# A change to a kernel

A Trainium2 kernel in raw Bass. Each change is traced through the code before it is run; then its result is given, and at the end why.

## The inputs

The reference program's inputs, by name, type and shape:

~~~text
x: float32 [50000, 128]
src: int32 [12500]
dst: int32 [12500]
edge_attr_128: float32 [12500, 128]
edge_attr_20: float32 [12500, 20]
edge_weight: float32 [12500]
L0_gnn_bn_weight: float32 [128]
L0_gnn_bn_bias: float32 [128]
L0_gnn_bn_mean: float32 [128]
L0_gnn_bn_var: float32 [128]
L0_gnn_t: float32 []
L0_gnn_W1: float32 [128, 256]
L0_gnn_b1: float32 [256]
L0_gnn_ln_weight: float32 [256]
L0_gnn_ln_bias: float32 [256]
L0_gnn_W2: float32 [256, 128]
L0_gnn_b2: float32 [128]
L1_gnn_w1: float32 [128, 128]
L1_gnn_b1: float32 [128]
L1_gnn_w2: float32 [128, 128]
L1_gnn_b2: float32 [128]
L1_gnn_gamma: float32 [128]
L1_gnn_beta: float32 [128]
L2_gnn_W_in2f: float32 [128, 128]
L2_gnn_W_f1: float32 [20, 128]
L2_gnn_b_f1: float32 [128]
L2_gnn_W_f2: float32 [128, 128]
L2_gnn_b_f2: float32 [128]
L2_gnn_W_o1: float32 [128, 128]
L2_gnn_b_o1: float32 [128]
L2_gnn_W_o2: float32 [128, 128]
L2_gnn_b_o2: float32 [128]
L3_gnn_W1l: float32 [128, 128]
L3_gnn_b1l: float32 [128]
L3_gnn_W1r: float32 [128, 128]
L3_gnn_W2l: float32 [128, 128]
L3_gnn_b2l: float32 [128]
L3_gnn_W2r: float32 [128, 128]
~~~

## The kernel

This version passes the check below. Parts that the changes do not touch are left out, as marked.

~~~python
import concourse.bass as bass
import numpy as np
from concourse import mybir
from contextlib import ExitStack
F32, BF16, I32 = mybir.dt.float32, mybir.dt.bfloat16, mybir.dt.int32
ALU, ACT, AX = mybir.AluOpType, mybir.ActivationFunctionType, mybir.AxisListType
N, E, D, RBF = 50000, 12500, 128, 20
P, R = 125, 4
G = P * R
NG, EG = N // G, E // G
SPLIT = 112
U = 4
EPS = 1e-5
NOWHERE = 100000
# ... lines 15 to 25 left out
class At:
    def __init__(self, k, c):
        self.k, self.c = k, c
        self.slot = c % U
# ... lines 30 to 37 left out
def wait(eng, sem, at, per=1, late=0, base=0):
# ... lines 39 to 43 left out
def wait_slot(eng, sems, at, per=16, late=0):
# ... lines 45 to 58 left out
def rows(table, at, base=0):
    ap = table[bass.ds(at.n * G + base, G), :] if not at.fixed() else table[at.n * G + base:at.n * G + base + G, :]
# ... lines 61 to 67 left out
    def sem(self, name):
        self.taken.append(self.nc.alloc_semaphore(name=name))
        return self.taken[-1]
# ... lines 71 to 76 left out
def sem_list(K, name, n=U):
    return [K.sem(f"{name}{i}") for i in range(n)]
def setup(nc, K, I):
    def keep(name, shape, dt=F32):
        return K.ctx.enter_context(nc.sbuf_tensor(name, shape, dt))
    def sem(name):
        return K.sem(name)
    K.ident = keep("ident", [128, 128])
    K.eps, K.one, K.tiny = keep("eps", [128, 1]), keep("one", [128, 1]), keep("tiny", [128, 1])
    K.bn_sum, K.fold, K.bs, K.bo = keep("bn_sum", [128, 2]), keep("fold", [128, 8]), keep("bs", [128, 1]), keep("bo", [128, 1])
    K.last = keep("last", [P, EG, R])
    K.spc, K.alone = keep("spc", [128, 128]), keep("alone", [128, 128])
    K.ones3 = keep("ones3", [128, 128], BF16)
    K.ones_all = K.ones3
    K.col = {n: i for i, n in enumerate(COLS)}
    K.cols = keep("cols", [128, len(COLS)])
    K.mats = keep("mats", [128, 1920])
    K.W1c, K.W2 = K.mats[:, 0:256], K.mats[:, 256:512].rearrange("p (h n) -> p h n", h=2)
    K.wi = {n: i for i, n in enumerate(WEIGHTS)}
    K.bo2_rows = K.mats[:, 1792:1920]
    K.wf1 = keep("wf1", [RBF, 128])
    K.bias, K.bias_y = keep("bias", [128, 384], BF16), keep("bias_y", [128, 512], BF16)
    K.bias_s, K.bias_u = keep("bias_s", [128, 512], BF16), keep("bias_u", [128, 512], BF16)
    K.twice, K.cm = keep("twice", [128, 128]), keep("cm", [128, 128])
    K.same = keep("same", [128, E + 1], BF16)
    K.half, K.ob = keep("half", [128, 1]), keep("ob", [128, 1])
# ... lines 103 to 109 stand in the diff
        def tmp(name, shape, dt=F32):
            return ctx.enter_context(nc.sbuf_tensor(name, shape, dt))
        rows_ = tmp("brows", [128, 384])
        part = [tmp(f"bpart{i}", [128, 384], BF16) for i in range(3)]
        rest = [tmp(f"brest{i}", [128, 384]) for i in range(2)]
        mean, mean2 = tmp("mean_w", [128, 2]), tmp("mean_w2", [128, 4])
        fl, fl2 = tmp("fl", [P, EG, R]), tmp("fl2", [P, EG, R])
        doubled, centred = sem("doubled"), sem("centred")
        cols_in, mats_in, rows_in, idx_in, f1_in = sem("cols_in"), sem("mats_in"), sem("rows_in"), sem("idx_in"), sem("f1_in")
        consts, made, sq, split, wide, slots = sem("consts"), sem("made"), sem("sq"), sem("split"), sem("wide"), sem("slots")
        with nc.Block() as block:
# ... lines 121 to 147 left out
            def _(pool):
# ... lines 149 to 153 left out
                nc.gpsimd.iota(K.slot[:, :, :], pattern=[[G, EG], [1, R]], base=N, channel_multiplier=R).then_inc(slots, 1)
# ... lines 155 to 157 left out
            def _(dve):
                chain = [0]
                def link(ins):
                    chain[0] += 1
                    ins.then_inc(made, 1)
                    dve.wait_ge(made, chain[0])
# ... lines 164 to 166 left out
                for a, b in ((0, 256), (256, 384)):
                    link(nc.vector.reduce_sum(mean[:, 0:1], rows_[:, a:b], AX.X))
# ... lines 169 to 186 left out
                link(nc.vector.reduce_sum(mean[:, 0:1], K.W1c, AX.X))
                link(nc.vector.tensor_scalar(mean[:, 1:2], mean[:, 0:1], 1.0 / 256, None, ALU.mult))
                link(nc.vector.tensor_scalar(K.W1c, K.W1c, mean[:, 1:2], None, ALU.subtract))
                link(nc.vector.reduce_sum(mean2[:, 0:2], K.W2, AX.X))
                link(nc.vector.tensor_scalar(mean2[:, 2:4], mean2[:, 0:2], 1.0 / 128, None, ALU.mult))
                for h in range(2):
                    link(nc.vector.tensor_scalar(K.W2[:, h, :], K.W2[:, h, :], mean2[:, 2 + h:3 + h], None, ALU.subtract))
                dve.wait_ge(sq, 2)
                link(nc.vector.tensor_tensor(K.c("s0"), K.c("tmp"), K.c("bn_weight"), ALU.mult))
                link(nc.vector.tensor_tensor(K.c("o0"), K.c("s0"), K.c("bn_mean"), ALU.mult))
                link(nc.vector.tensor_tensor(K.c("o0"), K.c("bn_bias"), K.c("o0"), ALU.subtract))
                dve.wait_ge(centred, 1)
# ... lines 199 to 204 stand in the diff
                link(nc.vector.tensor_scalar(fl2[:, :, :], fl[:, :, :], float(NOWHERE), None, ALU.mult))
                link(nc.vector.tensor_tensor(K.to_d[:, :, :], K.dst, fl2[:, :, :], ALU.add))
def scatter_rows(nc, pool, table, idx, data, sem, limit):
    for g in range(EG):
        for r in range(R):
            pool.indirect_dma_start(out=table, out_offset=bass.IndirectOffsetOnAxis(ap=idx[:, g, r:r + 1], axis=0),
                                    in_=data(g, r), in_offset=None, bounds_check=limit,
                                    oob_is_err=False).then_inc(sem, 16)
def gather_rows(nc, pool, data, table, idx, sem, before=lambda g: None):
    for g in range(EG):
        before(g)
        for r in range(R):
            pool.indirect_dma_start(out=data(g, r), out_offset=None, in_=table,
                                    in_offset=bass.IndirectOffsetOnAxis(ap=idx[:, g, r:r + 1], axis=0)).then_inc(sem(g), 16)
# ... lines 219 to 224 left out
def past(eng, sem, t, per=1):
    if t >= 0:
        eng.wait_ge(sem, (t + 1) * per)
# ... lines 228 to 242 left out
class Deferred:
    def __init__(self, nc, K, ctx):
        self.nc, self.K, self.count = nc, K, 0
        self.made, self.rows_in = K.sem("df_made"), K.sem("df_rows")
        self.rows, self.rest = [ctx.enter_context(nc.sbuf_tensor(f"df_{n}", [128, 2 * D], F32)) for n in ("rows", "rest")]
        self.part = [ctx.enter_context(nc.sbuf_tensor(f"df_part{i}", [128, 2 * D], BF16)) for i in range(3)]
        self.mean = ctx.enter_context(nc.sbuf_tensor("df_mean", [128, 2], F32))
    def load(self, sp):
        sp.dma_start(self.rows[:, :], self.K.I["brows"][:, 384:640]).then_inc(self.rows_in, 16)
    def link(self, dve, ins):
        self.count += 1
        ins.then_inc(self.made, 1)
        dve.wait_ge(self.made, self.count)
    def centre(self, dve, block):
        nc, mean = self.nc, self.mean
        self.link(dve, nc.vector.reduce_sum(mean[:, 0:1], block, AX.X))
        self.link(dve, nc.vector.tensor_scalar(mean[:, 1:2], mean[:, 0:1], 1.0 / 128, None, ALU.mult))
        self.link(dve, nc.vector.tensor_scalar(block, block, mean[:, 1:2], None, ALU.subtract))
    def on_vector(self, dve, n):
        nc, K, rows, rest, part = self.nc, self.K, self.rows, self.rest, self.part
# ... lines 263 to 268 left out
        elif n == 2:
            dve.wait_ge(self.rows_in, 16)
            self.centre(dve, rows[:, 0:D])
            self.centre(dve, rows[:, D:2 * D])
            self.link(dve, nc.vector.tensor_scalar(K.cm[:, :], K.ident[:, :], 1.0, -1.0 / 128, ALU.mult, ALU.add))
        elif n == 3:
            self.link(dve, nc.vector.tensor_copy(part[0][:, :], rows[:, :]))
            self.link(dve, nc.vector.tensor_tensor(rest[:, :], rows[:, :], part[0][:, :], ALU.subtract))
            self.link(dve, nc.vector.tensor_copy(part[1][:, :], rest[:, :]))
            self.link(dve, nc.vector.tensor_tensor(rows[:, :], rest[:, :], part[1][:, :], ALU.subtract))
            self.link(dve, nc.vector.tensor_copy(part[2][:, :], rows[:, :]))
# ... lines 280 to 286 left out
def gen_all(nc, K, out):
    ctx = ExitStack()
    def sb(n, shape, dt=F32, k=2):
        return [ctx.enter_context(nc.sbuf_tensor(f"g_{n}{i}", shape, dt)) for i in range(k)]
    def sem(n):
        return K.sem(f"g_{n}")
# ... lines 293 to 297 left out
    NX = 8
# ... lines 299 to 304 left out
    with ctx:
        X = sb("x", [128, G], k=NX)
# ... lines 307 to 311 left out
        node = sb("node", [P, N // P], I32, k=1)[0]
        pen = sb("pen", [128, E], BF16, k=1)[0]
        dT = sb("dT", [128, CH + 1], I32)
        XS, XD, AT = sb("xs", [P, R, D], k=3), sb("xd", [P, R, D], k=3), sb("at", [128, G], k=3)
# ... lines 316 to 323 left out
        xsT, hn, xdT, xdc, m2, ms, lg, mx0, mx, c1, d1, d2, ex, me, den, num, lden, inv, ag, ha, same, pens = [sem(n) for n in (
            "xsT", "hn", "xdT", "xdc", "m2", "ms", "lg", "mx0", "mx", "c1", "d1", "d2", "ex", "me", "den", "num", "lden", "inv",
            "ag", "ha", "same", "pens")]
        df = Deferred(nc, K, ctx)
        shifted = sem("shifted")
        noded, map_init, map_set, map_got = [sem(n) for n in ("noded", "map_init", "map_set", "map_got")]
        with nc.Block() as block:
            @block.gpsimd
            def _(pool):
                nc.gpsimd.iota(node[:, :], pattern=[[1, N // P]], base=0, channel_multiplier=N // P).then_inc(noded, 1)
                for g in range(EG):
                    past(pool, xsT, g - 3)
                    for r in range(R):
                        pool.indirect_dma_start(out=XS[g % 3][:, r, :], out_offset=None, in_=K.I["x"],
                                                in_offset=bass.IndirectOffsetOnAxis(ap=K.src[:, g, r:r + 1], axis=0)).then_inc(xs_in[g % 3], 16)
                    past(pool, xdT, g - 3)
                    for r in range(R):
                        pool.indirect_dma_start(out=XD[g % 3][:, r, :], out_offset=None, in_=K.I["x"],
                                                in_offset=bass.IndirectOffsetOnAxis(ap=K.dst[:, g, r:r + 1], axis=0)).then_inc(xd_in[g % 3], 16)
# ... lines 343 to 346 left out
                    for h in range(2 * g, min(2 * g + 2, EG)):
                        for r in range(R):
                            pool.indirect_dma_start(out=K.M, out_offset=bass.IndirectOffsetOnAxis(ap=K.to_d[:, h, r:r + 1], axis=0),
                                                    in_=K.slot[:, h, r:r + 1], in_offset=None, bounds_check=N - 1,
                                                    oob_is_err=False).then_inc(map_set, 16)
                    for h in range(max(0, 2 * g - 26), EG if g == EG - 1 else max(0, 2 * g - 24)):
                        for r in range(R):
                            pool.indirect_dma_start(out=K.from_[:, h, r:r + 1], out_offset=None, in_=K.M,
                                                    in_offset=bass.IndirectOffsetOnAxis(ap=K.src[:, h, r:r + 1], axis=0)).then_inc(map_got, 16)
                pool.wait_ge(map_got, 16 * EG * R)
            @block.sync
            def _(sp):
                def load(q, t):
                    past(sp, o, q - NX)
                    sp.dma_start(X[q % NX][:, :], K.I["xT"][128 * t:128 * t + 128, :]).then_inc(x_in[q % NX], 16)
# ... lines 362 to 364 left out
                def store(q):
                    kind, t = seq[q]
                    base = G * t + (N if kind == "edge" else 0)
# ... lines 368 to 370 left out
                def clear(q):
                    kind, t = seq[q]
                    move(sp, slots_of(K.acc, t, N if kind == "edge" else 0), zero[:, :], cleared)
# ... lines 374 to 383 left out
                df.load(sp)
# ... lines 385 to 389 left out
                move(sp, slots_of(K.acc, EG, N), zero[:, :], cleared)
# ... lines 391 to 395 left out
            def _(pe):
                def first(q, b):
# ... lines 398 to 415 left out
                def second(q):
                    past(pe, x1, q - 2)
                    for j in range(R):
                        nc.tensor.matmul(pO[q % 2][0:P, D * j:D * j + D], X[q % NX][:, P * j:P * j + P], K.twice[:, :], start=j == 0, stop=False)
# ... lines 420 to 431 left out
                def turn_xd(q, g):
                    past_slot(pe, xd_in, g, 64)
                    bank_free(("xd", g))
                    for j in range(R):
                        m = nc.tensor.transpose(pE[:, P * j:P * j + P], XD[g % 3][:, j, :], K.ident[0:P, 0:P])
                    m.then_inc(xdT, 1)
                uses = []
                walk(seq, [(-1, "edge", lambda q, g: uses.append(("xd", g))), (-8, "edge", lambda q, g: uses.append(("xs", g)))])
# ... lines 440 to 444 left out
                walk(seq, [(1, "all", lambda q: first(q, 0)), (-1, "edge", turn_xd), (1, "all", lambda q: first(q, 1)), (2, "all", turn_z),
                           (3, "all", second), (-8, "edge", turn_xs)])
            @block.scalar
            def _(act):
                def hidden(q):
# ... lines 450 to 455 left out
                    nc.scalar.activation(HT[q % 2][:, :], X[q % NX][:, :], ACT.Relu, bias=K.ob[:, :], scale=K.c("s0")).then_inc(hid, 1)
# ... lines 457 to 492 left out
                def own(q, g):
                    past(act, xdT, g)
                    past(act, o, q - NX)
                    nc.scalar.activation(X[q % NX][:, :], pE[:, 0:G], ACT.Identity, bias=K.half[:, :]).then_inc(xdc, 1)
# ... lines 497 to 515 left out
            def _(dve):
                def reduce(q):
                    past(dve, sq, 2 * q + 1)
                    past(dve, ls, q - 2)
                    nc.vector.reduce_sum(SS[q % 2][:, :], SQ[q % 2][:, :, :], AX.X).then_inc(red, 1)
# ... lines 521 to 526 left out
                def reduce_o(q):
                    past(dve, sqo, q)
                    past(dve, lo, q - 2)
                    nc.vector.reduce_sum(SO[q % 2][:, :], SQO[q % 2][:, :, :], AX.X).then_inc(so, 1)
# ... lines 531 to 535 left out
                def shift(q, t):
                    dve.wait_ge(x_in[q % NX], landed[q])
                    nc.vector.tensor_scalar(X[q % NX][:, :], X[q % NX][:, :], K.half[:, :], None, ALU.add).then_inc(shifted, 1)
# ... lines 539 to 605 left out
                walk(seq, [(0, "all", lambda q: df.on_vector(dve, q)), (-5, "edge", maximum), (1, "all", reduce), (-4, "edge", fall), (4, "all", reduce_o), (-1, "edge", share),
# ... lines 607 to 609 left out
class Prepared:
    def __init__(self, nc, K, bank, ctx):
        self.nc, self.K, self.bank = nc, K, bank
        self.made, self.told = K.sem("pr_made"), K.sem("pr_told")
        self.count = 0
    def link(self, dve, ins):
        self.count += 1
        ins.then_inc(self.made, 1)
        dve.wait_ge(self.made, self.count)
    def on_tensor(self, pe, n):
        nc, K, bank = self.nc, self.K, self.bank
# ... lines 621 to 627 left out
        nc, K, bank = self.nc, self.K, self.bank
# ... lines 629 to 637 left out
def gin(nc, K):
# ... lines 639 to 647 left out
    ctx = ExitStack()
    with ctx:
        def sb(n, shape, dt=F32, k=2):
            return [ctx.enter_context(nc.sbuf_tensor(f"gin_{n}{i}", shape, dt)) for i in range(k)]
        def sem(n):
            return K.sem(f"gin_{n}")
        X, HR = sb("x", [P, 2 * R, D], k=4), sb("hr", [P, 2 * R, D], k=3)
        XE, HE, XS = sb("xe", [P, R, D]), sb("he", [P, R, D]), sb("xs", [P, R, D], k=4)
        XT, UT, SUM = sb("xT", [128, G]), sb("uT", [128, G]), sb("sum", [128, G])
        SU = sb("su", [128, NQ], k=1)[0]
        QR, ACC, QD = sb("qr", [P, R * D]), sb("acc", [P, R * D]), sb("qd", [P, D], k=1)[0]
        map_, mask, neg = sb("map", [NG, G], I32, k=1)[0], sb("mask", [128, G], BF16, k=1)[0], sb("neg", [128, 128], BF16, k=1)[0]
        now, before = sb("now", [EG, G], I32, k=1)[0], sb("before", [EG, G], I32, k=1)[0]
# ... lines 661 to 663 left out
        xin, ein, got, kept, stored, stored_e = [sem_list(K, f"gin_{n}", k) for n, k in (
            ("xin", 4), ("ein", 2), ("got", 4), ("kept", 4), ("stored", 3), ("stored_e", 2))]
        xT, xs, sT, scan, u, ut, sq, acc, zeroed, hp, hr, masked, small_in, placed, made, turned, inv, totals = [sem(n) for n in (
            "xT", "xs", "sT", "scan", "u", "ut", "sq", "acc", "zeroed", "hp", "hr", "masked", "small_in", "placed", "made", "turned", "inv", "totals")]
        pr = Prepared(nc, K, pR[2], ctx)
        def rows_of(q):
            kind, t = seq[q]
            return X[t // 2 % 4][:, t % 2 * R:t % 2 * R + R, :] if kind == "node" else XE[t % 2][:, :, :]
# ... lines 672 to 674 left out
        with nc.Block() as block:
            @block.gpsimd
            def _(pool):
                nc.gpsimd.iota(place[:, :], pattern=[[1, G]], base=1, channel_multiplier=G,
                               allow_small_or_imprecise_dtypes=True).then_inc(placed, 1)
                for g in range(EG):
                    past(pool, sT, g - 4)
                    past_slot(pool, kept, g - 4, 32)
                    for r in range(R):
                        pool.indirect_dma_start(out=XS[g % 4][:, r, :], out_offset=None, in_=K.x1,
                                                in_offset=bass.IndirectOffsetOnAxis(ap=K.from_[:, g, r:r + 1], axis=0)).then_inc(got[g % 4], 16)
            @block.sync
            def _(sp):
                def load(q):
                    kind, t = seq[q]
                    if kind == "node":
                        if t % 2 == 0:
                            if t >= 8:
                                past(sp, xT, node_at[t - 7])
                            move(sp, halves(X[t // 2 % 4]), pair_of(K.x1, t // 2), xin[t // 2 % 4])
                    else:
                        if t >= 2:
                            past(sp, xT, dst_at[t - 2])
                        move(sp, flat(XE[t % 2]), slots_of(K.x1, t, N), ein[t % 2])
                def keep(q):
                    kind, g = seq[q]
                    if kind == "dst":
                        past_slot(sp, got, g, 16 * R)
                        move(sp, slots_of(K.xs1, g), flat(XS[g % 4]), kept[g % 4])
                def store(q):
                    kind, t = seq[q]
                    past(sp, hr, q)
                    if kind == "dst":
                        move(sp, slots_of(K.h, t, N), flat(HE[t % 2]), stored_e[t % 2])
# ... lines 709 to 713 left out
                for i in range(-6, NQ + 4):
                    if 0 <= i + 6 < NQ:
                        load(i + 6)
                    if 0 <= i < NQ:
                        keep(i)
# ... lines 719 to 731 left out
            def _(pe):
                def turn_s(q):
                    kind, g = seq[q]
                    if kind == "dst":
                        past_slot(pe, got, g, 16 * R)
# ... lines 737 to 751 left out
                def first(q):
# ... lines 753 to 776 left out
                for i in range(NQ + 2):
# ... lines 778 to 785 left out
                    if 0 <= i - 1 < NQ:
                        first(i - 1)
# ... lines 788 to 792 left out
            def _(act):
# ... lines 794 to 798 left out
                def square(q):
                    past(act, hp, q)
                    past(act, acc, q - 2)
# ... lines 802 to 813 left out
            def _(dve):
# ... lines 815 to 830 left out
                def add(q):
                    past(dve, sq, q)
                    past(dve, acc, q - 2)
                    past(dve, zeroed, 1)
                    nc.vector.tensor_tensor(ACC[q % 2][:, :], ACC[q % 2][:, :], QR[q % 2][:, :], ALU.add).then_inc(acc, 1)
                chain = [0]
                def link(ins):
                    chain[0] += 1
                    ins.then_inc(made, 1)
                    dve.wait_ge(made, chain[0])
# ... lines 841 to 865 left out
                nc.vector.tensor_scalar(mask[0:NG, :].rearrange("t (r p) -> t r p", r=R), map_[:, :].rearrange("t (p r) -> t r p", r=R),
                                        N - 0.5, None, ALU.is_gt).then_inc(masked, 1)
# ... lines 868 to 879 left out
                nc.vector.reduce_sum(K.bn_sum[:, 0:1], SU[:, :], AX.X).then_inc(totals, 1)
                past(dve, acc, NQ - 1)
                nc.vector.tensor_tensor(ACC[0][:, :], ACC[0][:, :], ACC[1][:, :], ALU.add).then_inc(totals, 1)
                past(dve, totals, 1)
                nc.vector.reduce_sum(QD[:, :], ACC[0][:, :].rearrange("p (r d) -> p d r", r=R), AX.X).then_inc(totals, 1)
# ... lines 885 to 887 left out
class Fold:
    def __init__(self, nc, K, pm, pa):
        self.nc, self.K, self.pm, self.pa = nc, K, pm, pa
        self.made, self.sq, self.e, self.ln, self.pc, self.hm = [K.sem(f"bn_{n}") for n in ("made", "sq", "e", "ln", "pc", "hm")]
        self.c = [K.fold[:, i:i + 1] for i in range(8)]
    def on_vector(self, dve):
        nc, K, c, n = self.nc, self.K, self.c, 1.0 / N
        chain = [0]
        def link(ins):
            chain[0] += 1
            ins.then_inc(self.made, 1)
            dve.wait_ge(self.made, chain[0])
# ... lines 900 to 917 left out
        nc, K, c = self.nc, self.K, self.c
# ... lines 919 to 928 left out
        nc, K = self.nc, self.K
# ... lines 930 to 932 left out
class Scaled:
    def __init__(self, nc, K, name, ctx, width=D):
        self.nc, self.K, self.width = nc, K, width
        self.sq_rows = ctx.enter_context(nc.sbuf_tensor(f"{name}_sq", [P, R, width], F32))
        self.s, self.l, self.r = [[ctx.enter_context(nc.sbuf_tensor(f"{name}_{n}{i}", [P, R], F32)) for i in range(2)] for n in "slr"]
# ... lines 938 to 942 left out
    def reduce(self, dve, k):
        past(dve, self.squared, k)
        past(dve, self.logged, k - 2)
        self.nc.vector.reduce_sum(self.s[k % 2][:, :], self.sq_rows[:, :, :], AX.X).then_inc(self.summed, 1)
# ... lines 947 to 967 left out
class Pairs:
    def __init__(self, nc, K, name, ctx):
        self.nc, self.K = nc, K
        self.sq_rows = ctx.enter_context(nc.sbuf_tensor(f"{name}_sq", [P, 2 * R, D], F32))
        self.s, self.l, self.r = [[ctx.enter_context(nc.sbuf_tensor(f"{name}_{n}{i}", [P, 2 * R], F32)) for i in range(2)] for n in "slr"]
# ... lines 973 to 977 left out
    def reduce(self, dve, k):
        past(dve, self.squared, k)
        past(dve, self.logged, k - 2)
        self.nc.vector.reduce_sum(self.s[k % 2][:, :], self.sq_rows[:, :, :], AX.X).then_inc(self.summed, 1)
# ... lines 982 to 996 left out
class Nodes:
    def __init__(self, nc, K, out, name, ctx, first, count, banks, outs=3):
        def sb(n, shape, dt=F32, k=2):
            return [ctx.enter_context(nc.sbuf_tensor(f"{name}_{n}{i}", shape, dt)) for i in range(k)]
        def sem(n):
            return K.sem(f"{name}_{n}")
        self.nc, self.K, self.table, self.begin, self.count = nc, K, out, first, count
        self.pH, self.pA, self.pX, self.pU, self.pC = banks
        self.outs = outs
        self.X, self.H, self.OUT = [sb(n, [P, 2 * R, D], k=k) for n, k in (("x", 3), ("h", 3), ("out", outs))]
# ... lines 1007 to 1015 left out
    def load(self, sp, k):
        if k < self.count:
# ... lines 1018 to 1020 left out
            move(sp, halves(self.X[k % 3]), pair_of(self.K.x1, self.begin + k), self.xin[k % 3])
# ... lines 1022 to 1116 left out
    def residual(self, dve, k, h):
        if k < self.count:
# ... lines 1119 to 1122 left out
            self.nc.vector.scalar_tensor_tensor(out=self.half(self.A[k % 2], h), in0=self.half(self.X[k % 3], h), scalar=2.0,
# ... lines 1124 to 1153 left out
class LateNodes(Nodes):
    def __init__(self, nc, K, out, name, ctx, first, count, banks):
        super().__init__(nc, K, out, name, ctx, first, count, banks, 2)
        self.WAS = [ctx.enter_context(nc.sbuf_tensor(f"{name}_was{i}", [P, 2 * R, D], F32)) for i in range(2)]
        self.SET = [ctx.enter_context(nc.sbuf_tensor(f"{name}_set{i}", [P, 2 * R], I32)) for i in range(2)]
# ... lines 1159 to 1191 left out
def nodes_alone(nc, K, out, count, side, ahead):
    ctx = ExitStack()
    with ctx:
        n = Nodes(nc, K, out, "al", ctx, 0, count, (K.ps[0], K.ps[1:3], K.ps[3:5], K.ps[5], K.pairs[3]))
        with nc.Block() as block:
# ... lines 1197 to 1204 left out
                        ahead(sp)
                n.all_stored(sp)
            @block.tensor
            def _(pe):
                nodes_on_pe(n, pe)
            @block.scalar
            def _(act):
                nc.scalar.preload_act_table_set("natural_log_exp_and_others")
                nodes_on_act(n, act)
            @block.vector
            def _(dve):
# ... lines 1216 to 1223 stand in the diff
            return [ctx.enter_context(nc.sbuf_tensor(f"{name}_{n}{i}", shape, dt)) for i in range(k)]
        def sem(n):
            return K.sem(f"{name}_{n}")
        X, H = sb("x", [P, R, D], k=3), sb("h", [P, R, D], k=3)
        F, EW, SR = sb("f", [RBF, G], k=3), sb("ew", [128, G], k=4), sb("sr", [P, G], I32, k=4)
        BT, XT, AB, SP, WT, SUM, MT = [sb(n, [128, G]) for n in ("bT", "x2T", "ab", "sp", "wT", "sum", "mT")]
        A, X2, MR, SEL = sb("a", [P, R, D]), sb("x2", [P, R, D], k=3), sb("mr", [P, R, D]), sb("sel", [P, R, G])
        RM = sb("rm", [P, R])
        SC, FR, CNT, DL = [sb(n, [P, EG, R], k=1)[0] for n in ("sc", "fr", "cnt", "dl")]
        order = ctx.enter_context(nc.sbuf_tensor("ef_order", [P, R, G], F32))
        trash = ctx.enter_context(nc.sbuf_tensor("ef_trash", [P, R], F32))
        inside, diff = [ctx.enter_context(nc.sbuf_tensor(n, [P, EG, R], F32)) for n in ("ef_inside", "ef_diff")]
        na = Scaled(nc, K, f"{name}_na", ctx)
        pT, pB, pX, pH, pG, pW, pM, pC = K.ps
# ... lines 1238 to 1246 stand in the diff
                nc.gpsimd.memset(order[:, :, :], 1.0).then_inc(tr, 1)
                pool.wait_ge(tr, 1)
                nc.gpsimd.affine_select(out=order[:, :, :], in_=order[:, :, :], compare_op=ALU.is_ge, fill=0.0, base=0,
# ... lines 1250 to 1255 stand in the diff
                    past(pool, added, k - 1, 16 * R)
                    sum_round(pool, K, CR, last - k, added)
                    if k >= 1:
                        h_rows(pool, K, CR, last - k + 1, got_h)
                past(pool, added, rounds - 1, 16 * R)
            @block.sync
            def _(sp):
                def load(k):
                    g = last - k
                    past(sp, a, k - 3)
                    past(sp, hT, k - 3)
                    move(sp, flat(H[k % 3]), slots_of(K.h, g, N), xin[k % 3])
                    move(sp, flat(X[k % 3]), slots_of(K.x1, g, N), xin[k % 3])
# ... lines 1269 to 1271 left out
                    past(sp, sel, k - 4)
                    sp.dma_start(EW[k % 4][:, :], K.I["ew"][g:g + 1, :].to_broadcast([128, G])).then_inc(sin[k % 4], 16)
                    sp.dma_start(SR[k % 4][:, :], K.I["srow"][g:g + 1, :].to_broadcast([P, G])).then_inc(sin[k % 4], 16)
                def keep(k):
                    past(sp, x2, k)
                    move(sp, slots_of(K.x2d, last - k), flat(X2[k % 3]), kept[k % 3])
                for i in range(EG + 3):
                    if i < EG:
                        load(i)
                    if i >= 3:
                        keep(i - 3)
# ... lines 1283 to 1285 left out
            def _(pe):
# ... lines 1287 to 1308 left out
                def first(k):
# ... lines 1310 to 1325 left out
                def combine(k):
                    past(pe, mr, k)
                    past(pe, sel, k)
                    past(pe, cr, k - 1)
# ... lines 1330 to 1333 left out
                    m.then_inc(cp, 1)
                bn.on_tensor(pe)
                steps(EG, [(0, turn), (0, first), (1, second), (1, turn_x2), (2, turn_m), (0, turn_back), (1, project), (2, combine)])
            @block.scalar
            def _(act):
# ... lines 1339 to 1354 left out
                    nc.scalar.activation(AB[k % 2][:, :], AB[k % 2][:, :], ACT.Exp, scale=-1.0).then_inc(e1, 1)
                def log(k):
                    past(act, e1, k)
                    nc.scalar.activation(AB[k % 2][:, :], AB[k % 2][:, :], ACT.Ln, bias=K.one[:, :]).then_inc(l1, 1)
                def positive(k):
                    past(act, g1, k)
                    past(act, wp, k - 2)
                    nc.scalar.activation(SP[k % 2][:, :], pG[:, 0:G], ACT.Relu, bias=K.c("bf1")).then_inc(rl, 1)
                def rows_m(k):
                    past(act, mT, k)
                    past(act, cp, k - 2)
# ... lines 1366 to 1371 stand in the diff
                steps(EG, [(1, na.log_of(act)), (1, lambda k: na.exp(act, k, rm)), (0, relu_b), (3, keep_c), (0, size), (0, positive),
                           (1, copy_x2), (0, expo), (2, rows_m), (0, lambda k: na.square(act, k, flat(A[k % 2]), a)), (0, log)])
            @block.vector
            def _(dve):
                def residual(k):
                    past(dve, back, k)
                    past_slot(dve, xin, k, 64)
                    past(dve, x2, k - 2)
                    nc.vector.scalar_tensor_tensor(out=A[k % 2][:, :, :], in0=X[k % 3][:, :, :], scalar=2.0, in1=banked(pB),
                                                   op0=ALU.mult, op1=ALU.add).then_inc(a, 1)
                def only_last(k):
                    past(dve, na.root, k)
                    past(dve, x2, k - 2)
                    nc.vector.tensor_tensor(RM[k % 2][:, :], na.r[k % 2][:, :], K.last[:, last - k, :], ALU.mult).then_inc(rm, 1)
# ... lines 1386 to 1390 left out
                def sums(k):
# ... lines 1392 to 1394 left out
                    c = G * (last - k)
# ... lines 1396 to 1413 left out
                def select(k):
                    i, g = k % 2, last - k
                    past_slot(dve, sin, k, 32)
                    past(dve, cp, k - 2)
# ... lines 1418 to 1421 left out
                    m.then_inc(sel, 1)
                def indices(n, lo, hi):
                    trashed = trash[:, :].rearrange("p (o r) -> p o r", o=1).to_broadcast([P, hi - lo, R])
                    past(dve, sel, last - lo)
                    nc.vector.tensor_tensor(DL[:, lo:hi, :], trashed, FR[:, lo:hi, :], ALU.subtract).then_inc(dl, 1)
                    past(dve, dl, n)
                    nc.vector.scalar_tensor_tensor(out=DL[:, lo:hi, :], in0=CNT[:, lo:hi, :], scalar=1.5, in1=DL[:, lo:hi, :],
                                                   op0=ALU.is_gt, op1=ALU.mult).then_inc(df, 1)
                    past(dve, df, n)
                    nc.vector.tensor_tensor(K.first[:, lo:hi, :], DL[:, lo:hi, :], FR[:, lo:hi, :], ALU.add).then_inc(fi, 1)
                def indices_of(k):
                    if k < rounds:
                        indices(k, last - k, last - k + 1)
                bn.on_vector(dve)
                dve.wait_ge(tr, 3)
                nc.vector.tensor_scalar(SC[:, :, :], K.src, 1.0, None, ALU.mult).then_inc(sc, 1)
                nc.vector.tensor_scalar(FR[:, :, :], K.from_[:, :, :], 1.0, None, ALU.mult).then_inc(sc, 1)
                dve.wait_ge(sc, 2)
                steps(EG, [(1, only_last), (2, indices_of), (1, apply), (1, select), (1, weights), (0, residual), (1, sums),
                           (0, na.reduce_of(dve)), (0, soft), (1, product)])
                indices(rounds, 0, EG - rounds)
                past(dve, fi, rounds)
                nc.vector.tensor_tensor(diff[:, :, :], K.from_[:, :, :], K.slot[:, :, :], ALU.subtract).then_inc(rows_a, 1)
                nc.vector.tensor_scalar(inside[:, :, :], K.from_[:, :, :], N - 0.5, None, ALU.is_gt).then_inc(rows_a, 1)
                dve.wait_ge(rows_a, 2)
                nc.vector.scalar_tensor_tensor(out=diff[:, :, :], in0=diff[:, :, :], scalar=float(E), in1=inside[:, :, :],
                                               op0=ALU.add, op1=ALU.mult).then_inc(rows_a, 1)
                dve.wait_ge(rows_a, 3)
                nc.vector.scalar_tensor_tensor(out=K.of_h3[:, :, :], in0=K.slot[:, :, :], scalar=float(N), in1=diff[:, :, :],
                                               op0=ALU.subtract, op1=ALU.add).then_inc(rows_b, 1)
                dve.wait_ge(rows_b, 1)
def sum_round(pool, K, CR, g, added):
    for r in range(R):
        pool.indirect_dma_start(out=K.acc, out_offset=bass.IndirectOffsetOnAxis(ap=K.first[:, g, r:r + 1], axis=0),
                                in_=CR[:, g, r * D:r * D + D], in_offset=None, compute_op=ALU.add).then_inc(added, 16)
def h_rows(pool, K, CR, m, got_h):
    for r in range(R):
        pool.indirect_dma_start(out=CR[:, m, r * D:r * D + D], out_offset=None, in_=K.h,
                                in_offset=bass.IndirectOffsetOnAxis(ap=K.from_[:, m, r:r + 1], axis=0)).then_inc(got_h, 16)
def sums_and_gather(K, CR, rounds, added, got_h, ins):
    def side(pool):
        h_rows(pool, K, CR, EG - rounds, got_h)
        for i, k in enumerate(range(rounds, EG)):
            past(pool, added, i - 1, 16 * R)
            sum_round(pool, K, CR, EG - 1 - k, added)
            if i >= 1:
                h_rows(pool, K, CR, EG - k, got_h)
        past(pool, added, EG - rounds - 1, 16 * R)
        h_rows(pool, K, CR, 0, got_h)
        for k in range(4):
            ins.get(pool, k)
        pool.wait_ge(got_h, 16 * R * EG)
    def ahead(sp):
        sp.wait_ge(added, 16 * R * (EG - rounds))
        for k in range(3):
            if k < 2:
                ins.load(sp, k)
            ins.load_d(sp, k)
# ... lines 1480 to 1489 stand in the diff
        return self.CR[:, k, :].rearrange("p (r d) -> p r d", r=R)
    def load(self, sp, k):
        move(sp, flat(self.X[k % 2]), slots_of(self.K.xs1, k), self.xin[k % 2])
    def load_d(self, sp, k):
        move(sp, flat(self.XD[k % 3]), slots_of(self.K.x2d, k), self.din[k % 3])
        move(sp, flat(self.YD[k % 3]), slots_of(self.K.acc, k, N), self.din[k % 3])
# ... lines 1496 to 1503 stand in the diff
    with ctx:
        def sb(n, shape, dt=F32, k=2):
            return [ctx.enter_context(nc.sbuf_tensor(f"{name}_{n}{i}", shape, dt)) for i in range(k)]
        def sem(n):
            return K.sem(f"{name}_{n}")
        X, Y, XD, YD = ins.X, ins.Y, ins.XD, ins.YD
        xin, din, got, IV = ins.xin, ins.din, ins.got, ins.IV
        K.taken += xin + din + got
        BT, YT, YTD = sb("bT", [128, G]), sb("yT", [128, G]), sb("ydT", [128, G])
        A, B, BD, C = sb("a", [P, R, D]), sb("b", [P, R, D], k=3), sb("bd", [P, R, D], k=3), ins.slot
        AB, SP, ABD, SPD = sb("ab", [128, G]), sb("sp", [128, G]), sb("abd", [128, G]), sb("spd", [128, G])
        XT, XTD, HT, HTD = sb("x3T", [128, G]), sb("x3dT", [128, G]), sb("hT", [128, G]), sb("hdT", [128, G])
        SUM, ME = sb("sum", [128, G]), sb("me", [128, G])
        HR, HRD = sb("hr", [P, R, D]), sb("hrd", [P, R, D])
# ... lines 1518 to 1520 left out
        kept_s, kept_d, kept_x, kept_t = [sem_list(K, f"em_{n}", 3) for n in ("kept_s", "kept_d", "kept_x", "kept_t")]
# ... lines 1522 to 1524 left out
            "rld", "spd", "upd", "b", "x3", "updd", "bd", "x3d", "x3T", "xt", "x3dT", "xdt", "u", "ht", "scan", "me", "ud", "htd",
            "bk", "hr", "bkd", "hrd", "cs", "done")]
        with nc.Block() as block:
            @block.gpsimd
            def _(pool):
                def get(k):
                    if k >= 4:
                        past(pool, yT, k - 4)
                        ins.get(pool, k)
                def put(k):
# ... lines 1535 to 1542 stand in the diff
                    pool.wait_ge(sent[i], 16 * R * ((EG - i + 3) // 4))
            @block.sync
            def _(sp):
                def load(k):
                    past(sp, a, k - 2)
                    if k >= 2:
                        ins.load(sp, k)
                def load_d(k):
                    past(sp, bd, k - 3)
                    past(sp, ydT, k - 3)
                    past(sp, me, k - 3)
                    if k >= 3:
                        ins.load_d(sp, k)
# ... lines 1556 to 1574 left out
            def _(pe):
                def turn(k):
                    past(pe, ydt, k - 1)
                    for j in range(R):
                        m = nc.tensor.transpose(pT[:, P * j:P * j + P], ins.slot(k)[:, j, :], K.ident[0:P, 0:P])
                    m.then_inc(hT, 1)
                def turn_y(k):
                    past(pe, bt, k)
                    past_slot(pe, got, k, 16 * R)
                    for j in range(R):
                        m = nc.tensor.transpose(pT[:, P * j:P * j + P], Y[k % 4][:, j, :], K.ident[0:P, 0:P])
                    m.then_inc(yT, 1)
                def turn_yd(k):
                    past_slot(pe, din, k, 80)
                    past(pe, yt, k)
                    for j in range(R):
                        m = nc.tensor.transpose(pT[:, P * j:P * j + P], YD[k % 3][:, j, :], K.ident[0:P, 0:P])
# ... lines 1592 to 1598 left out
                def first(k):
# ... lines 1600 to 1665 left out
                steps(EG, [(1, update_d), (0, turn), (2, back_hd), (0, turn_y), (0, turn_back), (1, turn_x3), (0, first),
# ... lines 1667 to 1733 left out
            def _(dve):
                def residual(k):
# ... lines 1736 to 1738 left out
                    nc.vector.scalar_tensor_tensor(out=A[k % 2][:, :, :], in0=X[k % 2][:, :, :], scalar=2.0, in1=banked(pB),
# ... lines 1740 to 1769 left out
                def join_d(k):
# ... lines 1771 to 1774 left out
                    nc.vector.tensor_tensor(BD[k % 3][:, :, :], XD[k % 3][:, :, :], banked(pO), ALU.add).then_inc(bd, 1)
# ... lines 1776 to 1793 left out
                def apply_c(k):
                    past(dve, nc_.root, k)
                    past(dve, hT, k)
                    nc.vector.tensor_tensor(C(k), banked(pC), nc_.times(k), ALU.mult).then_inc(done, 1)
# ... lines 1798 to 1800 left out
def edges_last(nc, K, out):
    name = "el"
    ctx = ExitStack()
    with ctx:
        def sb(n, shape, dt=F32, k=2):
            return [ctx.enter_context(nc.sbuf_tensor(f"{name}_{n}{i}", shape, dt)) for i in range(k)]
        def sem(n):
            return K.sem(f"{name}_{n}")
        n = LateNodes(nc, K, out, "lt", ctx, NG // 2 - LATE, LATE, (K.ps[0], K.ps[1:3], K.ps[3:5], K.ps[5], K.pairs[3]))
        NH = EG - 1
        H, XD = sb("h", [P, R, D], k=NH), sb("xd", [P, R, D], k=3)
        HT, SUM, ME, IV, HTD = sb("hT", [128, G]), sb("sum", [128, G]), sb("me", [128, G]), sb("iv", [128, G]), sb("hdT", [128, G], k=3)
        C = sb("c", [P, R, D], k=3)
        norm = Scaled(nc, K, f"{name}_n", ctx)
        pT, pC = K.ps[1:3], K.ps[3:5]
        got, din, sent = sem_list(K, "el_got", NH), sem_list(K, "el_din", 3), sem_list(K, "el_sent", 3)
        hT, ht, scan, me, cs, c, done = [sem(n) for n in ("hT", "ht", "scan", "me", "cs", "c", "done")]
        with nc.Block() as block:
            @block.gpsimd
            def _(pool):
                def get(k):
                    past(pool, hT, k - NH)
                    for r in range(R):
                        pool.indirect_dma_start(out=H[k % NH][:, r, :], out_offset=None, in_=K.h3,
                                                in_offset=bass.IndirectOffsetOnAxis(ap=K.of_h3[:, k, r:r + 1], axis=0)).then_inc(got[k % NH], 16)
                def put(k):
                    past(pool, done, k)
                    for r in range(R):
                        pool.indirect_dma_start(out=out, out_offset=bass.IndirectOffsetOnAxis(ap=K.to_d[:, k, r:r + 1], axis=0),
                                                in_=C[k % 3][:, r, :], in_offset=None, bounds_check=N - 1,
# ... lines 1831 to 1839 left out
            def _(sp):
                def load(k):
# ... lines 1842 to 1844 left out
                    move(sp, flat(XD[k % 3]), slots_of(K.x3d, k), din[k % 3])
# ... lines 1846 to 1856 left out
            def _(pe):
                def turn(k):
                    past_slot(pe, got, k, 16 * R)
# ... lines 1860 to 1879 left out
            def _(act):
# ... lines 1881 to 1886 left out
                steps(EG, [(1, lambda k: norm.square(act, k, flat(C[k % 3]), c)), (0, copy), (1, norm.log_of(act)),
                           (1, lambda k: norm.exp(act, k, done))])
            @block.vector
            def _(dve):
# ... lines 1891 to 1901 left out
                def residual(k):
                    past(dve, cs, k)
                    past_slot(dve, sent, k - 3, 16 * R)
                    nc.vector.tensor_tensor(C[k % 3][:, :, :], XD[k % 3][:, :, :], banked(pC[k % 2]), ALU.add).then_inc(c, 1)
                def apply(k):
                    past(dve, norm.root, k)
                    nc.vector.tensor_tensor(C[k % 3][:, :, :], C[k % 3][:, :, :], norm.times(k), ALU.mult).then_inc(done, 1)
# ... lines 1909 to 1912 left out
def program(nc, I, out):
    K = Kit(nc)
    K.I = I
    K.ctx = ExitStack()
    with K.ctx:
        K.pairs = [K.ctx.enter_context(nc.psum_tensor(f"banks{i}", [128, 1024], F32)) for i in range(4)]
        K.ps = [K.pairs[i // 2][:, 512 * (i % 2):512 * (i % 2) + 512] for i in range(8)]
        K.M = nc.dram_tensor("row_of", [N, 1], I32).ap()
        K.acc = nc.dram_tensor("acc", [N + E + G, D], F32).ap()
        K.x1 = nc.dram_tensor("x1", [N + E, D], F32).ap()
        K.h = nc.dram_tensor("h", [N + E, D], F32).ap()
        K.xs1, K.x2d, K.x3d = [nc.dram_tensor(n, [E, D], F32).ap() for n in ("x1_of_src", "x2_of_dst", "x3_of_dst")]
        K.h3 = nc.dram_tensor("h3", [2 * E, D], F32).ap()
        K.h3dT = nc.dram_tensor("h3_of_dst_T", [EG * 128, G], F32).ap()
        K.inv = nc.dram_tensor("inverse_count", [EG, G], F32).ap()
        setup(nc, K, I)
        K.end_phase()
        def sem(n):
            return K.sem(n)
        gen_all(nc, K, out)
        K.end_phase()
# ... lines 1934 to 1945 stand in the diff
        K.end_phase()
        edges_middle(nc, K, out, ins)
        K.end_phase()
        big.close()
        edges_last(nc, K, out)
        K.end_phase()
def laid_out(inputs):
    a = {k: np.asarray(v) for k, v in inputs.items()}
    vec = {"g0": a["L0_gnn_ln_weight"][0:128], "g1": a["L0_gnn_ln_weight"][128:256], "c0": a["L0_gnn_ln_bias"][0:128],
           "c1": a["L0_gnn_ln_bias"][128:256], "t": np.broadcast_to(a["L0_gnn_t"].reshape(1), (128,))}
    mats = [a["L0_gnn_W1"], a["L0_gnn_W2"][0:128], a["L0_gnn_W2"][128:256], a["L1_gnn_w1"], a["L1_gnn_w2"], a["L2_gnn_W_in2f"],
# ... lines 1957 to 1963 left out
    out = {
# ... lines 1965 to 1970 left out
        "cols": np.stack([a[k] if k else vec[n] for n, k in VECS], axis=1),
        "mats": np.concatenate(mats, axis=1),
        "brows": np.broadcast_to(np.concatenate(brows), (128, 640)),
        "idx": np.concatenate([by_slot(a["src"].astype(np.int32)), by_slot(dst), by_slot(np.concatenate([dst[1:], end]))], axis=1),
# ... lines 1975 to 1991 left out
~~~

## The check

Each version is built for the chip and then run in the instruction-level simulator with its race detector on. The run must end, and the outputs must be finite and agree with the reference within bounds. A version can fail by a data race, a semaphore race, a deadlock, NaN or inf, wrong values, a read of memory that it has not written, or a refusal by the build. The simulator fills memory that was never written with NaN and refuses most reads of bytes that still belong to an earlier tile. The race detector takes semaphore waits and drains, with what follows from them, as order. Queue order serves between TensorE's matmuls and transposes, except in the row-tile case below; on another engine it does not order a compute instruction's write after an earlier compute instruction's read, whatever the distance. It also counts as data races, when nothing orders them, two engines on one PSUM bank and 32-partition quadrant, reads included; two matmuls from different row tiles of one tiling mode into one bank and quadrant; and two Pool instructions in which different Q7 cores both read or both write the same 16 partitions, the cores being counted from each operand's start partition. A wait on an engine's compute instruction covers its earlier compute instructions. Most reads of SBUF or PSUM bytes last written under another tensor's name are refused, padding included.

## Change 1, to the kernel above

~~~diff
--- before.py
+++ after.py
@@ -103,7 +103,9 @@
     K.b2c, K.b1s, K.b1d = [keep(n, [128, 1]) for n in ("b2c", "b1s", "b1d")]
     idx = keep("idx", [P, 3, EG, R], I32)
     K.src, K.dst, nxt = idx[:, 0], idx[:, 1], idx[:, 2]
-    K.from_, K.first, K.of_h3, K.to_d, K.slot = [keep(n, [P, EG, R], I32) for n in ("from_", "first_", "of_h3", "to_d", "d_slot")]
+    K.of_h3, K.to_d, K.slot = [keep(n, [P, EG, R], I32) for n in ("of_h3", "to_d", "d_slot")]
+    K.from_all, K.first_all = [keep(n, [128, EG, R], I32) for n in ("from_", "first_")]
+    K.from_, K.first = K.from_all[0:P], K.first_all[0:P]
     K.c = lambda n: K.cols[:, K.col[n]:K.col[n] + 1]
     K.W = lambda n: K.mats[:, 512 + 128 * K.wi[n]:640 + 128 * K.wi[n]]
     with ExitStack() as ctx:
@@ -199,6 +201,8 @@
                 link(nc.vector.tensor_scalar(K.half[:, :], K.ps[0][:, 0:1], 0.25, None, ALU.mult))
                 link(nc.vector.tensor_tensor(K.ob[:, :], K.c("s0"), K.half[:, :], ALU.mult))
                 link(nc.vector.tensor_tensor(K.ob[:, :], K.c("o0"), K.ob[:, :], ALU.subtract))
+                link(nc.vector.memset(K.from_all[:, :, :], 0))
+                link(nc.vector.memset(K.first_all[:, :, :], NOWHERE))
                 dve.wait_ge(idx_in, 16)
                 link(nc.vector.tensor_tensor(fl[:, :, :], K.dst, nxt, ALU.is_equal))
                 link(nc.vector.tensor_scalar(K.last[:, :, :], fl[:, :, :], -1.0, 1.0, ALU.mult, ALU.add))
@@ -1216,8 +1220,8 @@
                 steps(count, [(1, on(n.apply_a, dve)), (1, on(n.add_alone, dve)), (3, on(n.apply_c, dve)), (0, on(n.residual, dve, 0)),
                               (1, on(n.reduce_b, dve)), (0, on(n.residual, dve, 1)), (1, on(n.apply_b, dve)), (0, on(n.reduce_a, dve)),
                               (2, on(n.reduce_c, dve))])
-def edges_first(nc, K, CR, rounds, got_h):
-    name, last = "ef", EG - 1
+def edges_first(nc, K, CR_all, rounds, got_h):
+    name, last, CR = "ef", EG - 1, CR_all[0:P]
     ctx = ExitStack()
     with ctx:
         def sb(n, shape, dt=F32, k=2):
@@ -1238,9 +1242,9 @@
         bn = Fold(nc, K, pC, pM)
         xin, fin, sin, kept = [sem_list(K, f"{name}_{n}", k) for n, k in (("xin", 3), ("fin", 3), ("sin", 4), ("kept", 3))]
         (hT, bt, back, a, rm, x2, x2T, xt, hp, scan, g1, ab, e1, l1, rl, sp_, wp, wt, mt, mT, mr, sc, sel, dl, df, fi, cp, cr, tr, added,
-         rows_a, rows_b) = [sem(n) for n in (
+         rows_a, rows_b, blank) = [sem(n) for n in (
             "hT", "bt", "back", "a", "rm", "x2", "x2T", "xt", "hp", "scan", "g1", "ab", "e1", "l1", "rl", "sp", "wp", "wt", "mt", "mT", "mr",
-            "sc", "sel", "dl", "df", "fi", "cp", "cr", "tr", "added", "rows_a", "rows_b")]
+            "sc", "sel", "dl", "df", "fi", "cp", "cr", "tr", "added", "rows_a", "rows_b", "blank")]
         with nc.Block() as block:
             @block.gpsimd
             def _(pool):
@@ -1250,6 +1254,9 @@
                                         pattern=[[P, R], [-1, G]], channel_multiplier=1).then_inc(tr, 1)
                 nc.gpsimd.iota(trash[:, :], pattern=[[P, R]], base=N + E, channel_multiplier=1,
                                allow_small_or_imprecise_dtypes=True).then_inc(tr, 1)
+                pool.wait_ge(tr, 3)
+                nc.gpsimd.memset(CR_all[96:128, :, :], 0.0).then_inc(blank, 1)
+                past(pool, blank, 0)
                 for k in range(rounds):
                     past(pool, cr, k)
                     past(pool, fi, k)
@@ -1366,6 +1373,8 @@
                     nc.scalar.activation(flat(MR[k % 2]), pM[0:P, :], ACT.Copy).then_inc(mr, 1)
                 def keep_c(k):
                     past(act, cp, k)
+                    if k == 0:
+                        past(act, blank, 0)
                     nc.scalar.activation(CR[:, last - k, :], pC[0:P, :], ACT.Copy).then_inc(cr, 1)
                 nc.scalar.preload_act_table_set("natural_log_exp_and_others")
                 bn.on_scalar(act)
@@ -1480,10 +1489,11 @@
     return side, ahead
 class Inputs:
     def __init__(self, nc, K, CR, ctx):
-        def sb(n, k):
-            return [ctx.enter_context(nc.sbuf_tensor(f"em_{n}{i}", [P, R, D], F32)) for i in range(k)]
-        self.K, self.CR = K, CR
-        self.X, self.XD, self.YD, self.Y = sb("x", 2), sb("xd", 3), sb("yd", 3), sb("y", 4)
+        def sb(n, k, rows=P):
+            return [ctx.enter_context(nc.sbuf_tensor(f"em_{n}{i}", [rows, R, D], F32)) for i in range(k)]
+        self.K, self.CR_all, self.CR = K, CR, CR[0:P]
+        self.X, self.XD, self.YD, self.Y_all = sb("x", 2), sb("xd", 3), sb("yd", 3), sb("y", 4, 128)
+        self.Y = [y[0:P] for y in self.Y_all]
         self.IV = [ctx.enter_context(nc.sbuf_tensor(f"em_iv{i}", [128, G], F32)) for i in range(3)]
         self.xin, self.din, self.got = K.lasting("em_xin", 2), K.lasting("em_din", 3), K.lasting("em_got", 4)
     def slot(self, k):
@@ -1496,8 +1506,8 @@
         sp.dma_start(self.IV[k % 3][:, :], self.K.inv[k:k + 1, :].to_broadcast([128, G])).then_inc(self.din[k % 3], 16)
     def get(self, pool, k):
         for r in range(R):
-            pool.indirect_dma_start(out=self.Y[k % 4][:, r, :], out_offset=None, in_=self.K.acc,
-                                    in_offset=bass.IndirectOffsetOnAxis(ap=self.K.from_[:, k, r:r + 1], axis=0)).then_inc(self.got[k % 4], 16)
+            pool.indirect_dma_start(out=self.Y_all[k % 4][:, r, :], out_offset=None, in_=self.K.acc,
+                                    in_offset=bass.IndirectOffsetOnAxis(ap=self.K.from_all[:, k, r:r + 1], axis=0)).then_inc(self.got[k % 4], 16)
 def edges_middle(nc, K, out, ins):
     name = "em"
     ctx = ExitStack()
@@ -1535,8 +1545,8 @@
                     past(pool, done, k)
                     past_slot(pool, sent, k - 1, 16 * R)
                     for r in range(R):
-                        pool.indirect_dma_start(out=out, out_offset=bass.IndirectOffsetOnAxis(ap=K.first[:, k, r:r + 1], axis=0),
-                                                in_=C(k)[:, r, :], in_offset=None, bounds_check=N - 1,
+                        pool.indirect_dma_start(out=out, out_offset=bass.IndirectOffsetOnAxis(ap=K.first_all[:, k, r:r + 1], axis=0),
+                                                in_=ins.CR_all[:, k, r * D:r * D + D], in_offset=None, bounds_check=N - 1,
                                                 oob_is_err=False).then_inc(sent[k % 4], 16)
                 steps(EG, [(0, get), (5, put)])
                 for i in range(4):
@@ -1934,12 +1944,13 @@
         gin(nc, K)
         K.end_phase()
         big = ExitStack()
-        CR = big.enter_context(nc.sbuf_tensor("combined", [P, EG, R * D], F32))
+        CR_all = big.enter_context(nc.sbuf_tensor("combined", [128, EG, R * D], F32))
+        CR = CR_all[0:P]
         ROUNDS, PAIRS = 10, NG // 2 - LATE
         got_h = K.lasting("h_got", 1)[0]
-        edges_first(nc, K, CR, ROUNDS, got_h)
+        edges_first(nc, K, CR_all, ROUNDS, got_h)
         K.end_phase()
-        ins = Inputs(nc, K, CR, big)
+        ins = Inputs(nc, K, CR_all, big)
         side, ahead = sums_and_gather(K, CR, ROUNDS, sem("added"), got_h, ins)
         nodes_alone(nc, K, out, PAIRS, side, ahead)
         K.taken.append(got_h)
~~~

### Trace

1. The diff, hunk by hunk.
- `setup` allocation: `from_` and `first_` grow from [125, 25, 4] to [128, 25, 4] int32; `K.from_` and `K.first` become views `[0:P]`.
- `setup` vector block: two linked memsets, `from_all` to 0 and `first_all` to `NOWHERE` = 100000; `made` gains 2.
- `edges_first` signature: takes `CR_all`; `CR = CR_all[0:P]`.
- New semaphore `blank`.
- Pool: `wait_ge(tr, 3)`, memset of `CR_all[96:128, :, :]` to 0, increment of `blank`, own wait on it.
- `keep_c`: waits for `blank` at k = 0.
- `Inputs`: `em_y0..3` grow to 128 rows; `Y` becomes a list of `[0:P]` views.
- `get`: gathers 128 rows from `K.acc` into `Y_all` through `from_all`.
- `put` in `edges_middle`: scatters 128 rows from `CR_all` through `first_all`.
- `program`: `combined` becomes [128, 25, 512] fp32.

2. Space. The allocator reserves the bytes on all 128 partitions whatever dim 0 is. Per partition `combined` stays 25 × 512 × 4 = 51200 bytes, `from_` and `first_` 400 bytes each, each `em_y` 2048 bytes. Growth is zero, and one semaphore is added.

3. The two memsets in `setup`. Both are VectorE writes to SBUF int32 from partition 0; 0 and 100000 are below 2^24 and so exact in fp32. `link` increments `made` and waits for the running `chain[0]`, so the count adjusts itself. Does another engine wait on `made` with a constant? The printed waits on `made` are all in `link`. Lines 121 to 157 are left out. The memsets stand late in the chain, after the read of `K.ps[0]`, so a wait on an earlier `made` value would still name the same instruction. The neighbours (`K.ob`, then `fl`) touch other tensors.

4. Later writers of those index tensors. `gen_all` gathers into `K.from_[:, h, r:r + 1]`, partitions 0 to 124, after `K.end_phase()`. `indices` writes `K.first[:, lo:hi, :]`, partitions 0 to 124, three phases later. Partitions 125 to 127 keep 0 and 100000, written under the same tensor names `from_` and `first_`. Could `K.first` be rewritten between its use as an `acc` index and its use in `put`? `put` uses `bounds_check=N - 1` into `out`, so an omitted line may rewrite it. Lines written for the 125-row name reach only the `[0:P]` view, which leaves the three pad rows intact.

5. The Pool memset and its neighbours on Pool. Before it stand memset (`tr` = 1), `affine_select` (`tr` = 2) and `iota` (`tr` = 3). The memset starts at partition 96, so by the detector's count core 0 writes partitions 96 to 111, which `affine_select` and `iota` write with core 6. Is that pair unordered? `pool.wait_ge(tr, 3)` orders it after all three. Only these three lines increment `tr`, so 3 is its final value, and `dve.wait_ge(tr, 3)` waits for the same value. After the memset, `past(pool, blank, 0)` is `wait_ge(blank, 1)`, which holds back every later Pool instruction, `sum_round` and `h_rows` among them. The operand is SBUF, fp32, 32 partitions from a quadrant boundary, 12800 contiguous elements each, which GpSimd may write.

6. The memset against earlier owners of the bytes. `combined` is allocated after `gin` and `K.end_phase()`, so earlier users of those addresses belong to finished phases. The memset is a write and gives partitions 96 to 127 the name `combined`.

7. The memset against `keep_c`. The overlap is partitions 96 to 124. At k = 0, `keep_c` waits `cp` ≥ 1 and `blank` ≥ 1, then writes `CR[:, 24, :]`. At k = 12 it writes slot 12 and at k = 24 slot 0, with no new wait. Is a single wait enough? The wait blocks the ScalarE stream once, and every later `keep_c` is issued after it has passed, so each follows the memset's completion. `blank` has one increment and two waits for 1, which only that increment can meet. No cycle forms: the memset depends only on `tr`, fed by Pool itself, whereas Pool's wait on `cr` comes later.

8. Other writers of `CR`. `h_rows` writes `CR[:, m, r * D:r * D + D]` over 125 partitions: slots 24 down to 16 in `edges_first` (k = 1 to 9), the rest in `side`, which still receives the 125-row view from `program`. `apply_c` writes `C(k)` = `ins.slot(k)`, built on `self.CR = CR[0:P]`. Partitions 125 to 127 stay zero from the memset through to `put`.

9. The widened gather `get`. For k = 0 to 3 it is issued in `side` after `past(pool, added, EG - rounds - 1, 16 * R)`, that is `added` ≥ 15 × 64 = 960, all 15 accumulate rounds of that phase. For k = 4 to 24 it follows `past(pool, yT, k - 4)`, which frees slot k % 4. The three pad rows carry index 0 and read `K.acc` row 0, inside 63000 rows. Was row 0 written? `clear(q)` moves zeros to `slots_of(K.acc, t, 0)` for node groups, and t = 0 covers row 0; the loop calling `clear` is left out. Node rows are also the rows that `from_` names for sources without an edge slot. No printed line writes `K.acc` after the last `sum_round`. A source may repeat within a DMA. Pad partitions of `Y_all` are written only by `get`, four trips apart, ordered through `got` and `yT`; `turn_y` reads `Y[k % 4]`, 125 rows. Each DMA still adds 16, so `16 * R` = 64 per trip stands.

10. The widened scatter `put`. Trip 0 waits `done` ≥ 1 and reads `CR_all[:, 0, 0:128]` through `[:, 0, 384:512]`; trip 24 reads slot 24. These are the bytes of `C(k)[:, r, :]` plus three zero rows. Pad indices are 100000 > 49999. Do three equal indices break uniqueness? The Trainium skill's "DMA: Bandwidth & Descriptors" requires unique destination indices because duplicate writes compete; here `bounds_check=N - 1` with `oob_is_err=False` is the device `to_d` relies on by adding `NOWHERE`, and rows past the bound write nothing. Index and data both span 128 partitions. The `sent` counts are unchanged: 64 × 7 = 448 for slot 0, 64 × 6 = 384 for the others.

11. Weighing. No fault follows from the printed lines. The riskiest new access is the read of `CR_all` partitions 125 to 127 in `put`, with the write overlap on 96 to 124; the memset supplies the bytes, and `past(act, blank, 0)` with `past(pool, blank, 0)` closes the order. The residual doubts are the omitted call of `clear` for `acc` row 0 and omitted uses of the new views. The version is expected to pass.

Verdict before the run: it passes the check (chance of passing: 85 in 100).

### Result

The version passed the check. It also gave the right result on a Trainium2 chip.

## Why change 1 passed

A near version failed with a data race:

~~~text
RaceCondition: Serialization hazard (Pool instruction with Q7 core 0 writing SBUF partitions 96-111 then Pool instruction with Q7 core 6 writing SBUF partitions 96-111): the earlier instruction is Pool instruction #513 and engine Pool is only synchronized with Pool instructions through #512 when the current instruction issues; two Q7 cores both reading, or both writing, the same 16 SBUF partitions at the same time can corrupt data and hang the Pool engine (seen on trn2 hardware). Make the Pool engine wait for the earlier instruction's completion before it issues the current one.
Earlier instruction:
[cut]
~~~

From that version to this one:

~~~diff
--- before.py
+++ after.py
@@ -1249,5 +1249,4 @@
             @block.gpsimd
             def _(pool):
-                nc.gpsimd.memset(CR_all[96:128, :, :], 0.0).then_inc(blank, 1)
                 nc.gpsimd.memset(order[:, :, :], 1.0).then_inc(tr, 1)
                 pool.wait_ge(tr, 1)
@@ -1256,4 +1255,7 @@
                 nc.gpsimd.iota(trash[:, :], pattern=[[P, R]], base=N + E, channel_multiplier=1,
                                allow_small_or_imprecise_dtypes=True).then_inc(tr, 1)
+                pool.wait_ge(tr, 3)
+                nc.gpsimd.memset(CR_all[96:128, :, :], 0.0).then_inc(blank, 1)
+                past(pool, blank, 0)
                 for k in range(rounds):
                     past(pool, cr, k)
~~~

The riskiest spot is the new Pool memset of `CR_all[96:128, :, :]`. The check counts Q7 cores from each operand's start partition, so this memset writes partitions 96 to 111 with core 0. The memset of `order`, `affine_select` and the `iota` of `trash` start at partition 0 and write those partitions with core 6. The deciding rule stands in the check and in the message: two Pool instructions whose different cores write the same 16 partitions need a wait or an explicit drain between them.

In the near version the memset came first, directly before `nc.gpsimd.memset(order[:, :, :], 1.0)`, with no wait. The message reports core 0, then core 6, on partitions 96-111, the earlier being #513, so likely that pair. On trn2 this has been seen to corrupt data and hang the engine, as the message says; the near version was not run on a chip. The passing version puts `pool.wait_ge(tr, 3)` before the memset and `past(pool, blank, 0)` after it, ordering it on both sides. Dropping only one of the two waits is not run.

The Trainium skill's "GPSIMD Engine Reference" agrees that consecutive Pool instructions are no barrier between cores.

The trace in hindsight. Step 5 decided it: it counted core 0 against core 6 on partitions 96 to 111 and closed both sides with `pool.wait_ge(tr, 3)` and `past(pool, blank, 0)`. Step 7 closed the overlap with `keep_c`. 

Steps 3, 4 and 9 rested on left-out lines: outside waits on `made`, a possible rewrite of `K.first`, and the loop calling `clear`. Step 10 inferred from `to_d` that rows past `bounds_check` write nothing. The pass settles that `acc` row 0 was written before the pad rows read it, and that omitted uses of the new views fit. The chip run shows that the pad index 100000 spoiled no output.

To carry over. When a change adds a Pool instruction whose operand starts at another partition than those of its Pool neighbours, work out which core writes each 16-partition group, counted from the start partition. Check for a completion wait or an explicit drain on Pool both before and after it.
